# A change to a kernel

A Trainium2 kernel in Tile. Each change is traced through the code before it is run; then its result is given, and at the end why.

## The reference

~~~python
import numpy as np
import jax
import jax.numpy as jnp
def _softmax(x, axis=-1):
    return jax.nn.softmax(x, axis=axis)
def _gelu(x):
    return jax.nn.gelu(x, approximate=True)
def _silu(x):
    return jax.nn.silu(x)
def _sigmoid(x):
    return jax.nn.sigmoid(x)
def _layernorm(x, axis=-1, eps=1e-5):
    m = jnp.mean(x, axis=axis, keepdims=True)
    v = jnp.var(x, axis=axis, keepdims=True)
    return (x - m) / jnp.sqrt(v + eps)
def _scatter_add(tgt, idx, src, axis=0):
    return tgt.at[idx].add(src)
def _segment_sum(src, seg, n):
    return jax.ops.segment_sum(src, seg, n)
kernel_name = 'mk_conv_preact_d2_conv_nchw48_bc757a'
def setup_inputs(seed: int = 0):
    np.random.seed(seed)
    _w = jnp.asarray
    def _rec_inputs():
        import jax
        import jax.numpy as jnp
        _gk = jax.random.key(seed)
        x = -0.0004039 + 1 * jax.random.normal(jax.random.fold_in(_gk, 1), (32, 48, 64, 128), jnp.float32)
        return x
    x = _rec_inputs()
    def _L0_conv_setup():
        import jax, jax.numpy as jnp
        import numpy as np
        B, C, H, W = (32, 48, 64, 128)
        K = 5
        def _conv1d(x, w, b):
            y = jax.lax.conv_general_dilated(x, w, window_strides=(1,), padding=[(2, 2)], dimension_numbers=('NCH', 'OIH', 'NCH'))
            return y + b[None, :, None]
        key = jax.random.key(seed)
        ks = jax.random.split(key, 7)
        s = 0.02
        return {'x': jax.random.normal(ks[0], (B, C, H, W), dtype=jnp.float32), 'down_w': jax.random.normal(ks[1], (C, C, K), dtype=jnp.float32) * s, 'down_b': jax.random.normal(ks[2], (C,), dtype=jnp.float32) * s, 'right_w': jax.random.normal(ks[3], (C, C, K), dtype=jnp.float32) * s, 'right_b': jax.random.normal(ks[4], (C,), dtype=jnp.float32) * s, 'left_w': jax.random.normal(ks[5], (C, C, K), dtype=jnp.float32) * s, 'left_b': jax.random.normal(ks[6], (C,), dtype=jnp.float32) * s}
    _L0_conv_all = _L0_conv_setup()
    _L0_conv_in = {k: v for k, v in _L0_conv_all.items() if k in ('down_w', 'down_b', 'right_w', 'right_b', 'left_w', 'left_b', )}
    del _L0_conv_all
    def _L1_conv_setup():
        import jax, jax.numpy as jnp
        import numpy as np
        B, C, H, W = (32, 48, 64, 128)
        K = 5
        def _conv1d(x, w, b):
            y = jax.lax.conv_general_dilated(x, w, window_strides=(1,), padding=[(2, 2)], dimension_numbers=('NCH', 'OIH', 'NCH'))
            return y + b[None, :, None]
        key = jax.random.key(seed)
        ks = jax.random.split(key, 7)
        s = 0.02
        return {'x': jax.random.normal(ks[0], (B, C, H, W), dtype=jnp.float32), 'down_w': jax.random.normal(ks[1], (C, C, K), dtype=jnp.float32) * s, 'down_b': jax.random.normal(ks[2], (C,), dtype=jnp.float32) * s, 'right_w': jax.random.normal(ks[3], (C, C, K), dtype=jnp.float32) * s, 'right_b': jax.random.normal(ks[4], (C,), dtype=jnp.float32) * s, 'left_w': jax.random.normal(ks[5], (C, C, K), dtype=jnp.float32) * s, 'left_b': jax.random.normal(ks[6], (C,), dtype=jnp.float32) * s}
    _L1_conv_all = _L1_conv_setup()
    _L1_conv_in = {k: v for k, v in _L1_conv_all.items() if k in ('down_w', 'down_b', 'right_w', 'right_b', 'left_w', 'left_b', )}
    del _L1_conv_all
    return {
        "x": x,
        "L0_conv_down_w": _L0_conv_in["down_w"],
        "L0_conv_down_b": _L0_conv_in["down_b"],
        "L0_conv_right_w": _L0_conv_in["right_w"],
        "L0_conv_right_b": _L0_conv_in["right_b"],
        "L0_conv_left_w": _L0_conv_in["left_w"],
        "L0_conv_left_b": _L0_conv_in["left_b"],
        "L1_conv_down_w": _L1_conv_in["down_w"],
        "L1_conv_down_b": _L1_conv_in["down_b"],
        "L1_conv_right_w": _L1_conv_in["right_w"],
        "L1_conv_right_b": _L1_conv_in["right_b"],
        "L1_conv_left_w": _L1_conv_in["left_w"],
        "L1_conv_left_b": _L1_conv_in["left_b"],
    }
def reference(x, L0_conv_down_w, L0_conv_down_b, L0_conv_right_w, L0_conv_right_b, L0_conv_left_w, L0_conv_left_b, L1_conv_down_w, L1_conv_down_b, L1_conv_right_w, L1_conv_right_b, L1_conv_left_w, L1_conv_left_b):
    import jax
    import jax.numpy as jnp
    def _L0_conv_ref(x, down_w, down_b, right_w, right_b, left_w, left_b):
        import jax, jax.numpy as jnp
        import numpy as np
        B, C, H, W = (32, 48, 64, 128)
        K = 5
        def _conv1d(x, w, b):
            y = jax.lax.conv_general_dilated(x, w, window_strides=(1,), padding=[(2, 2)], dimension_numbers=('NCH', 'OIH', 'NCH'))
            return y + b[None, :, None]
        Bb, Cc, Hh, Ww = x.shape
        def step(w, b):
            def f(carry, inp):
                nxt = inp + _conv1d(carry, w, b)
                return (nxt, nxt)
            return f
        xs = jnp.moveaxis(x, 2, 0)
        d0 = xs[0]
        _, d_rest = jax.lax.scan(step(down_w, down_b), d0, xs[1:])
        D = jnp.concatenate([d0[None], d_rest], 0)
        seq = jnp.concatenate([D[Hh - 3::-1], D[Hh - 1:Hh]], 0)
        u0 = D[Hh - 1]
        _, u_rest = jax.lax.scan(step(down_w, down_b), u0, seq)
        U = jnp.concatenate([u0[None], u_rest], 0)[::-1]
        ws = jnp.moveaxis(jnp.moveaxis(U, 0, 2), 3, 0)
        r0 = ws[0]
        _, r_rest = jax.lax.scan(step(right_w, right_b), r0, ws[1:])
        R = jnp.concatenate([r0[None], r_rest], 0)
        l0 = R[Ww - 1]
        _, l_rest = jax.lax.scan(step(left_w, left_b), l0, R[Ww - 2::-1])
        L = jnp.concatenate([l0[None], l_rest], 0)[::-1]
        return jnp.moveaxis(L, 0, 3)
    def _L1_conv_ref(x, down_w, down_b, right_w, right_b, left_w, left_b):
        import jax, jax.numpy as jnp
        import numpy as np
        B, C, H, W = (32, 48, 64, 128)
        K = 5
        def _conv1d(x, w, b):
            y = jax.lax.conv_general_dilated(x, w, window_strides=(1,), padding=[(2, 2)], dimension_numbers=('NCH', 'OIH', 'NCH'))
            return y + b[None, :, None]
        Bb, Cc, Hh, Ww = x.shape
        def step(w, b):
            def f(carry, inp):
                nxt = inp + _conv1d(carry, w, b)
                return (nxt, nxt)
            return f
        xs = jnp.moveaxis(x, 2, 0)
        d0 = xs[0]
        _, d_rest = jax.lax.scan(step(down_w, down_b), d0, xs[1:])
        D = jnp.concatenate([d0[None], d_rest], 0)
        seq = jnp.concatenate([D[Hh - 3::-1], D[Hh - 1:Hh]], 0)
        u0 = D[Hh - 1]
        _, u_rest = jax.lax.scan(step(down_w, down_b), u0, seq)
        U = jnp.concatenate([u0[None], u_rest], 0)[::-1]
        ws = jnp.moveaxis(jnp.moveaxis(U, 0, 2), 3, 0)
        r0 = ws[0]
        _, r_rest = jax.lax.scan(step(right_w, right_b), r0, ws[1:])
        R = jnp.concatenate([r0[None], r_rest], 0)
        l0 = R[Ww - 1]
        _, l_rest = jax.lax.scan(step(left_w, left_b), l0, R[Ww - 2::-1])
        L = jnp.concatenate([l0[None], l_rest], 0)[::-1]
        return jnp.moveaxis(L, 0, 3)
    def _gn(v, G=16, eps=1e-5):
        B_, C_, H_, W_ = v.shape
        g = v.reshape(B_, G, C_ // G, H_, W_)
        m = jnp.mean(g, axis=(2, 3, 4), keepdims=True)
        s = jnp.var(g, axis=(2, 3, 4), keepdims=True)
        return ((g - m) / jnp.sqrt(s + eps)).reshape(v.shape)
    def _ln_c(v, eps=1e-6):
        m = jnp.mean(v, axis=1, keepdims=True)
        s = jnp.var(v, axis=1, keepdims=True)
        return (v - m) / jnp.sqrt(s + eps)
    def _ln_t(v, eps=1e-5):
        m = jnp.mean(v, axis=-1, keepdims=True)
        s = jnp.var(v, axis=-1, keepdims=True)
        return (v - m) / jnp.sqrt(s + eps)
    def _to_tokens(v):
        B_, C_, H_, W_ = v.shape
        return v.reshape(B_, C_, H_ * W_).transpose(0, 2, 1)
    def _from_tokens(t, like):
        B_, C_, H_, W_ = like.shape
        return t.transpose(0, 2, 1).reshape(B_, C_, H_, W_)
    x = x + _L0_conv_ref(_gn(x), L0_conv_down_w, L0_conv_down_b, L0_conv_right_w, L0_conv_right_b, L0_conv_left_w, L0_conv_left_b)
    x = x + _L1_conv_ref(_gn(x), L1_conv_down_w, L1_conv_down_b, L1_conv_right_w, L1_conv_right_b, L1_conv_left_w, L1_conv_left_b)
    return x
~~~

## The kernel

This version passes the check below. Parts that the changes do not touch are left out, as marked.

~~~python
from contextlib import ExitStack
import concourse.bass as bass
import concourse.tile as tile
from concourse import mybir
from concourse._compat import with_exitstack
F32 = mybir.dt.float32
AF = mybir.ActivationFunctionType
ALU = mybir.AluOpType
C = 48
ODD = 64
P = ODD + C
TAPS = 5
GROUPS = 16
GN_EPS = 1e-5
SIDES = (slice(0, C), slice(ODD, ODD + C))
GB = 8
E8 = 8
FULL = 128
NG = E8 * C // FULL
NQ = 4
LOAD = 16
DOWN, RIGHT, LEFT = range(3)
PIECES = (
# ... lines 24 to 34 left out
PRODUCTS = (
# ... lines 36 to 45 left out
PHASES = (
# ... lines 47 to 60 left out
def kernel_body(
    ctx: ExitStack,
    tc: tile.TileContext,
    x: bass.AP,
    w: bass.AP,
# ... lines 66 to 68 left out
):
    nc = tc.nc
    B, _, H, W = x.shape
    NK = W // E8
    NH = H // E8
    KQ = NK // NQ
    WQ = W // NQ
    N = NK * GB
    RUN = KQ * GB
    LINE = E8 * RUN
    UNIT = NH * LINE
    SLOT = 2 * NG * UNIT
    HALF = H // 2
    NGRP = B // GB
    BN = 512
    NBN = H * W // (2 * BN)
    CHANNEL = H * W * GB
    PAD = 1024
    assert N == FULL and SLOT == NG * HALF * N and SLOT == 6 * UNIT
    cpool = ctx.enter_context(tc.tile_pool(name="cpool", bufs=1))
    stat_pool = ctx.enter_context(tc.tile_pool(name="stat", bufs=1))
    dram = ctx.enter_context(tc.tile_pool(name="dram", bufs=1, space=bass.MemoryType.DRAM))
    ps_step = ctx.enter_context(
        tc.tile_pool(name="ps_step", bufs=1, space=bass.MemoryType.PSUM)
    )
    ps_rows = ctx.enter_context(
        tc.tile_pool(name="ps_rows", bufs=1, space=bass.MemoryType.PSUM)
    )
    ps_stat = ctx.enter_context(
        tc.tile_pool(name="ps_stat", bufs=1, space=bass.MemoryType.PSUM)
    )
    def const(shape, name):
        return cpool.tile(shape, F32, tag=name, name=name)
    arena = const([FULL, 3 * SLOT + 4 * UNIT], "arena")
    slot = [arena[:, i * SLOT : (i + 1) * SLOT] for i in range(3)]
    stage = arena[:, 3 * SLOT :].rearrange("p (i n) -> p i n", i=4)
    wt = {k: const([FULL, NG, NG * FULL], f"w{k}") for k in ("right", "left")}
    downs = const([FULL, 2, NG, NG * FULL], "downs")
    wt |= {f"down{i}": downs[:, i] for i in range(2)}
    bd = const([FULL, NG, 2, 3], "bd")
    mask_sb = const([P, P], "mask_sb")
    maskp = const([P, NG, FULL], "maskp")
    mask_in = const([FULL, NG, P], "mask_in")
    last = const([FULL, NG * N], "last")
    junk = const([FULL, BN], "junk")
    def kept(name):
        return [
            dram.tile([C, CHANNEL + PAD], F32, tag=f"{name}{g}", name=f"{name}{g}")[:, 0:CHANNEL]
            for g in range(NGRP)
        ]
    source = [kept("xin"), kept("mid")]
    ups = [kept("upa"), kept("upb")]
    taps = [
        [dram.tile([C, TAPS, C], F32, tag=f"taps{i}{j}", name=f"taps{i}{j}") for j in range(3)]
        for i in range(2)
    ]
    spill = [
        dram.tile([2 * NG, FULL, UNIT], F32, tag=f"spill{i}", name=f"spill{i}")
        for i in range(4)
    ]
    HELD = (2, 1, 0)
    held = {
        j: dram.tile([C, 2 * CHANNEL // NQ], F32, tag=f"held{j}", name=f"held{j}") for j in HELD
    }
    def by_row(t, e, h0, h1):
        t = t.rearrange("c (i q a e n) -> e a c i q n", i=E8, q=NQ, a=NH, e=E8)[e, h0 // E8]
        return t[:, h0 % E8 : h0 % E8 + h1 - h0].rearrange("c i q n -> c (i q) n")
    def lines(t, h0, h1):
        t = t.rearrange("c (i q a n) -> a c i q n", i=E8, q=NQ, a=NH)[h0 // E8]
        return t[:, h0 % E8 : h0 % E8 + h1 - h0].rearrange("c i q n -> c (i q) n")
    def by_col(t, e, j):
        return t.rearrange("c (i q n) -> i q c n", i=E8, q=NQ)[e, j]
    def dma(dst, src, queue=None):
        (queue or nc.sync).dma_start(dst, src)
    tail = {}
    def in_order(fn, *args):
        traced = nc.cur_bb.bb.instructions
        n = len(traced)
        fn(*args)
        for ins in traced[n:]:
            if ins.engine in tail:
                tc.add_manual_dep(
                    ins,
                    tail[ins.engine].name,
                    mybir.DependencyInfo(
                        mybir.DependencyClass.NoSync, mybir.DependencyReason.DATA
                    ),
                    reason="in_order",
                )
            tail[ins.engine] = ins
    def pieces(o):
        return [(e, c0, c1, p0) for e, c0, c1, g, p0 in PIECES if g == o]
    coeffs = {}
    def slots(k):
        return (0, 1, 2) if k % 2 == 0 else (2, 1, 0)
    def load_weights(key: str, layer: int, way: int, dma=dma):
        t = taps[layer][way]
        for j in range(TAPS):
            d, si = divmod(TAPS - 1 - j, 2)
            dma(t[:, j], w[SIDES[si], layer, way, d, SIDES[0]])
        nc.gpsimd.memset(wt[key], 0.0)
        for e, c0, c1, i, p0 in PIECES:
            to = C * (e - TAPS // 2) - FULL * (i - 1)
            dma(
                wt[key][p0 : p0 + c1 - c0, i, to : to + TAPS * C],
                t[c0:c1].rearrange("c k m -> c (k m)"),
            )
    def load_constants(dma):
        dma(mask_sb, mask)
        for e, c0, c1, o, p0 in PIECES:
            dma(bd[p0 : p0 + c1 - c0, o], bias[c0:c1])
            dma(mask_in[p0 : p0 + c1 - c0, o], mask[c0:c1])
    def spread_masks():
        for e, c0, c1, o, p0 in PIECES:
            nc.gpsimd.tensor_copy(maskp[:, o, p0 : p0 + c1 - c0], mask_sb[:, c0:c1])
        nc.gpsimd.tensor_scalar(mask_in, mask_in, 2.0 / E8, None, ALU.mult)
    def stat_tile(shape, name, key):
        return stat_pool.tile(shape, F32, tag=name, name=f"{name}_{key}")
    def scaling(key, layer, g, averages, masks):
        n = len(masks)
        yield from averages(key)
        mean_p, var_p = averages.result
        def average(ps, rhs):
            for i in range(n):
                nc.tensor.matmul(ps, masks[i], rhs[:, i], start=i == 0, stop=i == n - 1)
        def expand(ps, rhs):
            for o in range(NG):
                nc.tensor.matmul(ps[:, o], maskp[:, o], rhs, start=True, stop=True)
        def small(name):
            return stat_tile([FULL, NG, GB], name, key)
        ps = ps_stat.tile([FULL, 2 * NG + 2, GB], F32, tag="ps_stat", name=f"ps_{key}")
        average(ps[0:P, 0], mean_p)
        yield
        mean_c = stat_tile([P, GB], "mean_c", key)
        nc.vector.tensor_copy(mean_c, ps[0:P, 0])
        yield
        expand(ps[:, 1 : 1 + NG], mean_c)
        yield
        mean = small("mean")
        nc.vector.tensor_copy(mean, ps[:, 1 : 1 + NG])
        at = mean if n > 1 else mean_c.unsqueeze(1)
        np_ = FULL if n > 1 else P
        spare = small("dev")
        dev = spare[0:np_, 0:n]
        nc.vector.tensor_tensor(dev, mean_p, at, ALU.subtract)
        nc.vector.tensor_tensor(dev, dev, dev, ALU.mult)
        nc.vector.tensor_tensor(dev, dev, var_p, ALU.add)
        yield
        average(ps[0:P, 1 + NG], dev)
        yield
        var_c = stat_tile([P, GB], "var_c", key)
        nc.vector.tensor_copy(var_c, ps[0:P, 1 + NG])
        yield
        expand(ps[:, 2 + NG :], var_c)
        yield
        var = small("var")
        nc.vector.tensor_scalar(var, ps[:, 2 + NG :], GN_EPS, None, ALU.add)
        std = small("std")
        nc.scalar.activation(std, var, AF.Sqrt)
        yield
        yield
        r0 = std
        nc.vector.reciprocal(r0, std)
        t0 = spare
        nc.vector.tensor_tensor(t0, var, r0, ALU.mult)
        nc.vector.tensor_tensor(t0, t0, r0, ALU.mult)
        yield
        nc.vector.tensor_scalar(t0, t0, -0.5, 1.5, ALU.mult, ALU.add)
        scale, offset = (
            stat_pool.tile(
                [FULL, NG, GB], F32, tag=f"{t}{layer}{g}", name=f"{t}{layer}{g}"
            )
            for t in ("scale", "offset")
        )
        nc.vector.tensor_tensor(scale, r0, t0, ALU.mult)
        nc.vector.scalar_tensor_tensor(offset, mean, -1.0, scale, ALU.mult, ALU.mult)
        coeffs[layer, g] = scale, offset
    class InputStats:
        def __init__(self, key, nv):
            self.nv = nv
            if nv:
                self.st = stat_tile([P, nv, NBN * 6], "bn", key)
            if nv < GB:
                self.sum, self.neg, self.dev2 = (
                    stat_tile([P, GB, NBN], f"{n}_x", key)[:, nv:] for n in ("sum", "neg", "dev2")
                )
        def take(self, i, nat, b):
            for n in range(nat.shape[-1] // BN):
                at = slice(6 * (i + n), 6 * (i + n + 1))
                nc.vector.bn_stats(self.st[:, b, at], nat[:, b, n * BN : (n + 1) * BN])
# ... lines 259 to 310 left out
        def __init__(self, key):
            self.st = stat_tile([FULL, NG * GB, NQ * 6], "bn", key)
        def take(self, j, g, nat, b):
            view = nat.rearrange("p (n b) -> p b n", b=GB)
            nc.vector.bn_stats(self.st[:, g * GB + b, 6 * j : 6 * (j + 1)], view[:, b])
        def __call__(self, key):
            mv = stat_tile([FULL, NG, GB, 2], "mv_r", key)
            for g in range(NG):
                for b in range(GB):
                    nc.vector.bn_aggr(mv[:, g, b], self.st[:, g * GB + b])
                yield
            self.result = mv[:, :, :, 0], mv[:, :, :, 1]
    class ResultStatsA:
        def __init__(self, key):
            self.sum, self.neg, self.dev2 = (
                stat_tile([FULL, NG * GB, NQ], n, key) for n in ("sum", "neg", "dev2")
            )
# ... lines 328 to 346 left out
        def __call__(self, key):
# ... lines 348 to 353 left out
            nc.vector.tensor_tensor(
                dev, dev, mean.unsqueeze(2).to_broadcast([FULL, NG * GB, NQ]), ALU.add
            )
            nc.vector.tensor_tensor(dev, dev, dev, ALU.mult)
            yield
            nc.vector.scalar_tensor_tensor(
                dev, self.dev2, 1.0 / n, dev, ALU.mult, ALU.add
            )
            var = stat_tile([FULL, NG * GB], "var_r", key)
            nc.vector.tensor_reduce(var, dev, mybir.AxisListType.X, ALU.add)
            nc.vector.tensor_scalar(var, var, 1.0 / NQ, None, ALU.mult)
            yield
            self.result = tuple(t.rearrange("p (g b) -> p g b", g=NG) for t in (mean, var))
    x_masks = [mask_sb]
    r_masks = [mask_in[:, g] for g in range(NG)]
    def take_in(g, h0, nat):
        n = nat.shape[-1] // W
        for s in range(2):
            h = h0 + s * n
            if n < E8:
                dma(
                    nat[SIDES[s]],
                    x[g * GB : (g + 1) * GB, :, h : h + n].rearrange("b c h w -> c b (h w)"),
                )
            else:
                for b in range(GB):
                    take_batch(g, b, h, s, nat)
    def take_batch(g, b, h, s, nat):
        n = nat.shape[-1] // W
        dma(nat[SIDES[s], b], x[g * GB + b, :, h : h + n].rearrange("c h w -> c (h w)"))
    def permute(nat, r0, perm, engines):
        rows = perm.shape[-1] // (W * GB)
        src = nat.rearrange("p b (r q k e) -> p r q e k b", q=NQ, k=KQ, e=E8)
        dst = perm.rearrange("p (r q e k b) -> p r q e k b", r=rows, q=NQ, e=E8, b=GB)
        for i in range(rows * NQ):
            r, q = divmod(i, NQ)
            eng = engines[i * len(engines) // (rows * NQ)]
            copy = eng.copy if eng is nc.scalar else eng.tensor_copy
            copy(dst[:, r, q], src[:, r0 + r, q])
    def put_out(g, h, perm, stride):
        n = perm.shape[-1] // (W * GB)
        for s in range(2):
            dma(
                lines(source[0][g], h + s * stride, h + s * stride + n),
                perm[SIDES[s]].rearrange("p (m n) -> p m n", n=LINE),
            )
    def row_views(k):
        return [slot[i].rearrange("p (o h n) -> p o h n", o=NG, h=HALF) for i in slots(k)]
    def row(k, h):
        return row_views(k)[h // HALF][:, :, h % HALF]
    def move_rows(k, h0, h1, to_dram):
        _, layer, g = PHASES[k]
        view = row_views(k)[h0 // HALF]
        t = (ups if to_dram else source)[layer][g]
        for h in range(h0, h1, E8):
            end = min(h1, h + E8)
            for o in range(NG):
                for e, c0, c1, p0 in pieces(o):
                    here = view[p0 : p0 + c1 - c0, o, h % HALF : h % HALF + end - h]
                    here = here.rearrange("p h (q n) -> p (h q) n", q=NQ)
                    there = by_row(t, e, h, end)[c0:c1]
                    if to_dram:
                        dma(there, here)
                    else:
                        dma(here, there)
    def scale_rows(k, h0, h1):
        _, layer, g = PHASES[k]
        scale, offset = coeffs[layer, g]
        view = row_views(k)[h0 // HALF][:, :, h0 % HALF : h0 % HALF + h1 - h0]
        view = view.rearrange("p o h (k b) -> p o b h k", b=GB)
        for b in range(GB):
            for o in range(NG):
                args = view[:, o, b], scale[:, o, b : b + 1], offset[:, o, b : b + 1]
                nc.scalar.activation(
                    args[0], args[0], AF.Identity, bias=args[2], scale=args[1]
                )
    def scale_at_once(k, h0, h1, eng):
        _, layer, g = PHASES[k]
        view = row_views(k)[h0 // HALF][:, :, h0 % HALF : h0 % HALF + h1 - h0]
        view = view.rearrange("p o h (k b) -> p o (h k) b", b=GB)
        for t, op in zip(coeffs[layer, g], (ALU.mult, ALU.add)):
            t = t.unsqueeze(2).to_broadcast([FULL, NG, (h1 - h0) * NK, GB])
            eng.tensor_tensor(view, view, t, op)
    UNITS = [(g, half) for g in range(NG) for half in range(2)]
    def quarter(k, j):
        return slot[slots(k)[j % 3]].rearrange("p (o s n) -> p s o n", s=2, o=NG)
    def load_unit(k, j, i, a0=0, a1=NH, e0=0, e1=E8, queue=None):
        _, layer, pair = PHASES[k]
        o, half = UNITS[i]
        part = slice(a0 * LINE, a1 * LINE)
        for e, c0, c1, p0 in pieces(o):
            if not e0 <= e < e1:
                continue
            dma(
                quarter(k, j)[p0 : p0 + c1 - c0, half, o, part],
                by_col(ups[layer][2 * pair + half], e, j)[c0:c1, part],
                queue,
            )
    def spill_unit(k, i, back):
        _, layer, pair = PHASES[k]
        o, half = UNITS[i]
        here, there = quarter(k, 0)[:, half, o], spill[2 * layer + pair][i]
        if back:
            dma(here, there)
        else:
            dma(there, here)
    HH = NH // 2
    def load_residual(k, j, i, nat):
        _, layer, pair = PHASES[k]
        if layer == 0:
            o, half = UNITS[i]
            t = source[0][2 * pair + half]
            for e, c0, c1, p0 in pieces(o):
                dma(nat[p0 : p0 + c1 - c0], by_col(t, e, j)[c0:c1])
            return
        o, r = divmod(i, 2)
        view = nat.rearrange("p (s n) -> p s n", s=2)
        part = slice(r * HH * LINE, (r + 1) * HH * LINE)
        for e, c0, c1, p0 in pieces(o):
            for s in range(2):
                dma(
                    view[p0 : p0 + c1 - c0, s],
                    by_col(source[1][2 * pair + s], e, j)[c0:c1, part],
                    nc.scalar,
                )
    def add_residual(k, j, i, nat):
        o, half = UNITS[i]
        unit = quarter(k, j)[:, half, o]
        nc.gpsimd.tensor_tensor(unit, unit, nat, ALU.add)
    def keep_result(k, j, i):
        _, layer, pair = PHASES[k]
        o, half = UNITS[i]
        for e, c0, c1, p0 in pieces(o):
            dma(
                by_col(source[1][2 * pair + half], e, j)[c0:c1],
                quarter(k, j)[p0 : p0 + c1 - c0, half, o],
            )
    def add_permuted(k, j, i, nat, perm, engines):
        o, r = divmod(i, 2)
        res = quarter(k, j)[:, :, o].rearrange(
            "p s (a e k b) -> p a s b k e", a=NH, e=E8, b=GB
        )[:, r * HH : (r + 1) * HH]
        inp = nat.rearrange("p (s a e k b) -> p a s b k e", s=2, a=HH, e=E8, b=GB)
        dst = perm.rearrange("p (a s b k e) -> p a s b k e", a=HH, s=2, b=GB, e=E8)
        for a in range(HH):
            for s in range(2):
                engines[(2 * a + s) % len(engines)].tensor_tensor(
                    dst[:, a, s], res[:, a, s], inp[:, a, s], ALU.add
                )
    def store_result(k, j, i, perm):
        pair = PHASES[k][2]
        o, r = divmod(i, 2)
        both = out[2 * pair * GB : 2 * (pair + 1) * GB]
        dst = both.rearrange("b c (a e) w -> e a c b w", e=E8)[..., j * WQ : (j + 1) * WQ]
        src = perm.rearrange("p (a b n) -> p a b n", a=HH, b=2 * GB)
        for a in range(HH):
            for e, c0, c1, p0 in pieces(o):
                to = nc.sync if a < HH // 2 else nc.scalar
                dma(dst[e, r * HH + a, c0:c1], src[p0 : p0 + c1 - c0, a], to)
    def hold_result(j, i, perm):
        o, r = divmod(i, 2)
        n = 2 * GB * WQ
        dst = held[j].rearrange("c (a e n) -> e c a n", e=E8, n=n)[:, :, r * HH : (r + 1) * HH]
        for e, c0, c1, p0 in pieces(o):
            dma(dst[e, c0:c1], perm[p0 : p0 + c1 - c0].rearrange("p (a n) -> p a n", n=n))
    def let_result(j, b, part):
        src = held[j][part].rearrange("c (h b n) -> b (c h) n", b=2 * GB, n=WQ)
        dst = out[b, part].rearrange("c h w -> (c h) w")
        dma(dst[:, j * WQ : (j + 1) * WQ], src[b])
    def step(key, weights, b_at, src, inp, dst, whole, part):
        ps = [
            ps_step.tile([FULL, N], F32, tag=f"step{o}", name=f"step{o}_{key}")
            for o in range(NG)
        ]
        left = [sum(1 for p in PRODUCTS if p[1] == o) for o in range(NG)]
        seen = [0] * NG
        for i, o, s in PRODUCTS:
            seen[o] += 1
            nc.tensor.matmul(
                part(whole(ps[o]), -s),
                weights[:, i, FULL * (o - NG * s - i + 1) : FULL * (o - NG * s - i + 2)],
                part(src(i), s),
                start=seen[o] == 1,
                stop=seen[o] == left[o],
            )
            if seen[o] == left[o]:
                layer, way = b_at
                nc.vector.scalar_tensor_tensor(
                    dst(o),
                    whole(ps[o]),
                    bd[:, o, layer, way : way + 1],
                    inp(o),
                    ALU.add,
                    ALU.add,
                )
    def row_step(k, h, prev, inp, name):
        _, layer, g = PHASES[k]
        def part(t, s):
            return t[:, max(0, s) * GB : N + min(0, s) * GB]
        step(
            f"{layer}{g}{name}{h}",
            wt[f"down{layer}"],
            (layer, DOWN),
            lambda i: prev[:, i],
            lambda o: inp[:, o],
            lambda o: row(k, h)[:, o],
            lambda ps: ps,
            part,
        )
    def col_step(k, way, v0, v1):
        _, layer, pair = PHASES[k]
        def col(v):
            kb, e = divmod(v, E8)
            j, kk = divmod(kb, KQ)
            view = slot[slots(k)[j % 3]].rearrange(
                "p (o m e k b) -> p o e k m b", o=NG, e=E8, k=KQ, b=GB
            )
            return lambda o: view[:, o, e, kk]
        def part(t, s):
            t = t.rearrange("p (s a) b -> p s a b", s=2)
            return t[:, :, max(0, s) : NH + min(0, s)] if s else t
        step(
            f"{layer}{pair}{'drl'[way]}{v1}",
            wt["right" if way == RIGHT else "left"],
            (layer, way),
            col(v0),
            col(v1),
            col(v1),
            lambda ps: ps.rearrange("p (m b) -> p m b", b=GB),
            part,
        )
    def scans(k):
        if PHASES[k][0] == "rows":
            for h in range(1, H):
                yield lambda h=h: row_step(k, h, row(k, h - 1), row(k, h), "d")
            end = last.rearrange("p (o n) -> p o n", o=NG)
            for h in range(H - 2, -1, -1):
                yield lambda h=h: row_step(
                    k, h, row(k, h + 1), row(k, h - 1) if h else end, "u"
                )
        else:
# ... lines 595 to 599 left out
    def at(t, fn, *args):
        agenda.append((t, len(agenda), fn, args))
    def spread(t, gen, every):
        def go(t):
            if next(gen, "end") != "end":
                at(t + every, go, t + every)
                agenda.sort(key=lambda a: a[:2])
        at(t, go, t)
    def plan_input(g, times, work, lag, nats, perms):
        stats = InputStats(f"x{g}", GB // 2 if g == 1 else 0)
        rows = nats[0].shape[-1] // W
        ahead, pieces_of = len(nats), rows * W // BN
        per = rows * W * GB // perms[0].shape[-1]
        for j, t in enumerate(times):
            nat = nats[j % ahead]
            if j == 0 and g > 1:
                at(t - 7, take_in, g, 0, nat)
            for i in range(per):
                perm, r = perms[i % len(perms)], i * rows // per
                at(t + i * work / per, permute, nat, r, perm, [nc.gpsimd])
                at(t + i * work / per + 4, put_out, g, 2 * rows * j + r, perm, rows)
            for b in range(stats.nv):
                at(t + lag + 1.25 * b, stats.take, pieces_of * j, nat, b)
            at(t + lag, stats.take_others, pieces_of * j, nat)
            if j + ahead < len(times):
                free = t + max(work, lag + 1.25 * stats.nv, 7)
                at(free, take_in, g, 2 * rows * (j + ahead), nat)
        spread(t + work + lag + (0, 0, 8, 5)[g], scaling(f"x{g}", 0, g, stats, x_masks), 1)
    def plan_rows(k, t0, prev):
# ... lines 629 to 642 left out
        for h0, h1 in zip(cuts, cuts[1:]):
            t = t0 + 2 * (H - 1) - h0
            if k == 0:
                t += 24 if h0 >= HALF else 40
            elif not following:
                t = t0 + 92 + 5 * (H - h1) / E8 + (34 if h1 <= HALF else 0)
            at(t, move_rows, k, h0, h1, True)
        at(
            t0 + H - 1,
            nc.gpsimd.tensor_copy,
            last.rearrange("p (o n) -> p o n", o=NG),
            row(k, H - 1),
        )
    def follows(k):
        _, layer, pair = PHASES[k]
        return PHASES[k - 1] == ("rows", layer, 2 * pair + 1)
    def plan_cols(k, t0, prev):
        _, layer, pair = PHASES[k]
        n = 2 * NG
        after = prev == "cols"
        for i in range(n):
            if follows(k) and UNITS[i][1] == 1:
                other = nc.scalar
                at(t0 - 31 + i, load_unit, k, 0, i, 4, NH, 0, E8, other)
                at(t0 - 13 + i, load_unit, k, 0, i, 2, 4, 0, E8, other)
                at(t0 - 6 + i / n, load_unit, k, 0, i, 1, 2, 0, E8, other)
# ... lines 669 to 677 left out
            at(t0 + 50 + 2 * i, load_unit, k, 3, i)
        final = k == len(PHASES) - 1
        left = t0 + W - 1
        end = left + W - 1
        for i in range(n):
            at(left + 64 + 2 * i, spill_unit, k, i, True)
        units = []
        for n_done, j in enumerate((3, 2, 1, 0)):
            every = 4.5
            if j == 0 and PHASES[k + 1 if not final else k][0] == "rows":
                every = 7
            units += [(left + 34 + 32 * n_done + every * i, j, i) for i in range(n)]
        stats = None
        if layer == 0:
            stats = ResultStatsV(f"r{2 * pair}"), ResultStatsA(f"r{2 * pair + 1}")
        tiles = [stage[:, i] for i in range(4)]
        nats, perms = (tiles, None) if layer == 0 else (tiles[0:2], tiles[2:4])
        if layer:
            nats.append(downs.rearrange("p i g n -> p (i g n)")[:, 0:UNIT])
        ahead = len(nats)
        for u, (t, j, i) in enumerate(units):
            nat = nats[u % ahead]
            o, half = UNITS[i]
            if u < ahead:
                at(left + 16, load_residual, k, j, i, nat)
            elif not (final and j == 0):
                at(units[u - ahead][0] + (3 if layer == 0 else 4.9), load_residual, k, j, i, nat)
            if layer == 0:
                at(t, add_residual, k, j, i, nat)
                at(t + 4, keep_result, k, j, i)
                unit = quarter(k, j)[:, half, o]
                if half == 0:
                    for b in range(GB):
                        at(t + 5 + b, stats[0].take, j, o, unit, b)
                else:
                    at(t + 1, stats[1].take, j, o, unit)
            elif not (final and j == 0):
                perm = perms[u % 2]
                at(t, add_permuted, k, j, i, nat, perm, [nc.gpsimd])
                if final or j not in held:
                    at(t + 5, store_result, k, j, i, perm)
                else:
                    at(t + 5, hold_result, j, i, perm)
        if layer == 0:
            t = units[-1][0] + 14
            g = 2 * pair
            spread(t, scaling(f"r{g}", 1, g, stats[0], r_masks), 1)
            spread(t + 20, scaling(f"r{g + 1}", 1, g + 1, stats[1], r_masks), 1)
        if layer and not final:
            for n in range(len(HELD) * 4 * GB):
                n_done, i = divmod(n, 4 * GB)
                part = slice(i % 2 * C // 2, (i % 2 + 1) * C // 2)
                at(end + 63 + 0.95 * n, let_result, HELD[n_done], i // 2, part)
        if final:
            at(left + 97, last_loads, k)
            at(end + 4, last_results, k)
    def last_tiles(k):
        s = slot[slots(k)[2]].rearrange("p (i n) -> p i n", i=2 * NG)
        return [s[:, i] for i in range(2 * NG)]
    def last_loads(k):
        for i, nat in enumerate(last_tiles(k)):
            load_residual(k, 0, i, nat)
    def last_results(k):
        for i, nat in enumerate(last_tiles(k)):
            o, r = divmod(i, 2)
            part = slice(r * HH * LINE, (r + 1) * HH * LINE)
            unit = quarter(k, 0)[:, :, o, part]
            nat = nat.rearrange("p (s n) -> p s n", s=2)
            nc.vector.tensor_tensor(unit, unit, nat, ALU.add)
            src = unit.rearrange("p s (a e k b) -> p a s b k e", a=HH, e=E8, b=GB)
            perm = stage[:, i % 4]
            dst = perm.rearrange("p (a s b k e) -> p a s b k e", a=HH, s=2, b=GB, e=E8)
            for a in range(HH):
                for s in range(2):
                    eng = (nc.scalar, nc.gpsimd, nc.vector)[(2 * a + s) % 8 % 3]
                    copy = eng.copy if eng is nc.scalar else eng.tensor_copy
                    copy(dst[:, a, s], src[:, a, s])
            store_result(k, 0, i, perm)
    starts = [0]
    for kind, *_ in PHASES:
        starts.append(starts[-1] + 2 * ((H if kind == "rows" else W) - 1))
    for k, (kind, layer, _) in enumerate(PHASES):
        (plan_rows if kind == "rows" else plan_cols)(k, starts[k], PHASES[k - 1][0])
    def wide_nat(i0, n):
        return arena[0:P, i0 : i0 + GB * n * W].rearrange("p (b m) -> p b m", b=GB)
    tiles = [stage[0:P, i] for i in range(4)]
    nats1 = [wide_nat(2 * SLOT + i * UNIT * 4, 8) for i in range(2)]
    plan_input(1, [starts[0] + 38 + 13 * j for j in range(4)], 11, 5, nats1, tiles[2:4])
    nats = [wide_nat(3 * SLOT, 4)]
    times = [starts[2] + 16 + 13.5 * j for j in range(8)]
    plan_input(2, times, 6, 6, nats, tiles[2:4])
    times = [t + 15 * j for t in (starts[3] + 42, starts[4] + 24) for j in range(4)]
    plan_input(3, times, 6, 7, nats, tiles[2:4])
    def more_weights(key, layer, way):
        load_weights(key, layer, way)
    at(starts[1] + 20, more_weights, "right", 0, RIGHT)
    at(starts[1] + 24, more_weights, "left", 0, LEFT)
    at(starts[3] + 10, more_weights, "down1", 1, DOWN)
    at(starts[7] + 50, more_weights, "right", 1, RIGHT)
    at(starts[7] + 54, more_weights, "left", 1, LEFT)
    def first_group():
        later = []
        def hold(dst, src):
            later.append((dst, src))
        def let_go(n):
            for _ in range(min(n, len(later))):
                dma(*later.pop(0))
        spare = {k: wt[k].rearrange("p i n -> p (i n)") for k in ("down1", "right", "left")}
        to_row = [spare["right"][0:C, i * FULL : (i + 1) * FULL] for i in range(9)]
        to_row += [spare["left"][0:C, 0:FULL]]
        one = last[0:C, 0 : C + 1]
        ident = dram.tile([C, C + 1], F32, tag="ident", name="ident")
        square = ident.rearrange("c n -> (c n)")[0 : C * C].rearrange("(c n) -> c n", n=C)
        def make_ident():
            nc.vector.memset(one, 0.0)
            nc.vector.memset(spare["right"], 0.0)
            nc.vector.memset(spare["left"], 0.0)
            dma(ident, one)
            nc.vector.memset(one[:, 0:1], 1.0)
            dma(ident[:, 0:1], one[:, 0:1])
            for m, (e, c0, c1, o, p0) in zip(to_row, PIECES):
                hold(m[c0:c1, p0 : p0 + c1 - c0], square[c0:c1, c0:c1])
        rows = HALF // 2
        parts = [wide_nat(SLOT + i * 2 * HALF * N * 2, rows) for i in range(2)]
        for b in range(2 * GB):
            i, b = divmod(b, GB)
            (nc.vector if b % 2 else nc.gpsimd).memset(parts[i][32:64, b], 0.0)
        def take(i, b):
            for s in range(2):
                take_batch(0, b, i * HALF + s * rows, s, parts[i])
        stats = InputStats("x0", GB)
        perms = [spare["down1"][0:P, 0 : W * GB]]
        perms += [row_views(0)[0][0:P, o, 24:32].rearrange("p h n -> p (h n)") for o in range(NG)]
        more = [spare[k][0:P, 0 : W * GB] for k in ("down1", "right", "left")]
        more += [slot[2][0:P, i * W * GB : (i + 1) * W * GB] for i in range(4)]
        def permute_row(i, r, *engines):
            ring = more if i else perms
            permute(parts[i], r, ring[r % len(ring)], engines)
        def put_row(i, r):
            ring = more if i else perms
            put_out(0, i * HALF + r, ring[r % len(ring)], rows)
        def rows_by_product(h0, n):
            src = parts[0][0:C].rearrange("p b (r k e) -> p e r k b", k=NK, e=E8)
            for o in range(NG):
                ps = ps_rows.tile([FULL, n * N], F32, tag=f"rows{o}", name=f"rows{o}_{h0}")
                mine = [(e, m) for m, (e, _, _, g, _) in zip(to_row, PIECES) if g == o]
                for i, (e, m) in enumerate(mine):
                    nc.tensor.matmul(
                        ps.rearrange("p (r k b) -> p r k b", r=n, b=GB),
                        m,
                        src[:, e, h0 : h0 + n],
                        start=i == 0,
                        stop=i == len(mine) - 1,
                    )
                nc.scalar.copy(
                    row_views(0)[0][:, o, h0 : h0 + n],
                    ps.rearrange("p (r n) -> p r n", n=N),
# ... lines 835 to 848 left out
        for r in range(8, 12):
            permute_row(0, r, nc.gpsimd, nc.scalar)
        for r in range(8, 12):
            put_row(0, r)
# ... lines 853 to 897 left out
    def catch_up(t):
        while agenda and agenda[0][0] <= t:
            _, _, fn, args = agenda.pop(0)
            in_order(fn, *args)
# ... lines 902 to 907 left out
_WAYS = ("down", "right", "left")
# ... lines 909 to 911 left out
    for layer in range(2):
# ... lines 913 to 923 left out
def _group_mask(np):
    group = np.full(P, -1)
    for s in SIDES:
        group[s] = np.arange(C) // (C // GROUPS)
    same = (group[:, None] == group[None, :]) & (group[:, None] >= 0)
    return np.where(same, np.float32(GROUPS / (2 * C)), np.float32(0))
def kernel(**inputs):
# ... lines 931 to 937 left out
    args = [
        nc.dram_tensor(name, a.shape, mybir.dt.from_np(a.dtype), kind="ExternalInput").ap()
        for name, a in arrays.items()
    ]
    args.append(nc.dram_tensor("out_0", x.shape, F32, kind="ExternalOutput").ap())
# ... lines 943 to 947 left out
~~~

## The check

Each version is built for the chip and then run in the instruction-level simulator with its race detector on. The run must end, and the outputs must be finite and agree with the reference within bounds. A version can fail by a data race, a semaphore race, a deadlock, NaN or inf, wrong values, a read of memory that it has not written, or a refusal by the build. The simulator fills memory that was never written with NaN and refuses most reads of bytes that still belong to an earlier tile. Tile gives a tile its slot at its first write; tiles of one tag take their slots in the order in which the code first writes them, while other ready work may be reordered; a deadlock over slots is found when the kernel is built.

## Change 1, to the kernel above

~~~diff
--- before.py
+++ after.py
@@ -128,7 +128,9 @@
     ]
     HELD = (2, 1, 0)
     held = {
-        j: dram.tile([C, 2 * CHANNEL // NQ], F32, tag=f"held{j}", name=f"held{j}") for j in HELD
+        (j, half): dram.tile([E8 * C, UNIT], F32, tag=f"held{j}{half}", name=f"held{j}{half}")
+        for j in HELD
+        for half in range(2)
     }
     def by_row(t, e, h0, h1):
         t = t.rearrange("c (i q a e n) -> e a c i q n", i=E8, q=NQ, a=NH, e=E8)[e, h0 // E8]
@@ -457,25 +459,12 @@
             dma(here, there)
         else:
             dma(there, here)
-    HH = NH // 2
     def load_residual(k, j, i, nat):
         _, layer, pair = PHASES[k]
-        if layer == 0:
-            o, half = UNITS[i]
-            t = source[0][2 * pair + half]
-            for e, c0, c1, p0 in pieces(o):
-                dma(nat[p0 : p0 + c1 - c0], by_col(t, e, j)[c0:c1])
-            return
-        o, r = divmod(i, 2)
-        view = nat.rearrange("p (s n) -> p s n", s=2)
-        part = slice(r * HH * LINE, (r + 1) * HH * LINE)
+        o, half = UNITS[i]
+        t = source[layer][2 * pair + half]
         for e, c0, c1, p0 in pieces(o):
-            for s in range(2):
-                dma(
-                    view[p0 : p0 + c1 - c0, s],
-                    by_col(source[1][2 * pair + s], e, j)[c0:c1, part],
-                    nc.scalar,
-                )
+            dma(nat[p0 : p0 + c1 - c0], by_col(t, e, j)[c0:c1], nc.scalar if layer else None)
     def add_residual(k, j, i, nat):
         o, half = UNITS[i]
         unit = quarter(k, j)[:, half, o]
@@ -488,38 +477,31 @@
                 by_col(source[1][2 * pair + half], e, j)[c0:c1],
                 quarter(k, j)[p0 : p0 + c1 - c0, half, o],
             )
-    def add_permuted(k, j, i, nat, perm, engines):
-        o, r = divmod(i, 2)
-        res = quarter(k, j)[:, :, o].rearrange(
-            "p s (a e k b) -> p a s b k e", a=NH, e=E8, b=GB
-        )[:, r * HH : (r + 1) * HH]
-        inp = nat.rearrange("p (s a e k b) -> p a s b k e", s=2, a=HH, e=E8, b=GB)
-        dst = perm.rearrange("p (a s b k e) -> p a s b k e", a=HH, s=2, b=GB, e=E8)
-        for a in range(HH):
-            for s in range(2):
-                engines[(2 * a + s) % len(engines)].tensor_tensor(
-                    dst[:, a, s], res[:, a, s], inp[:, a, s], ALU.add
-                )
+    def by_image(t):
+        return t.rearrange("p (a e k b) -> p a b k e", a=NH, e=E8, b=GB)
+    def by_w(t):
+        return t.rearrange("p (a b k e) -> p a b k e", a=NH, b=GB, e=E8)
+    def add_permuted(k, j, i, nat, perm):
+        o, half = UNITS[i]
+        res = by_image(quarter(k, j)[:, half, o])
+        for a in range(NH):
+            nc.gpsimd.tensor_tensor(by_w(perm)[:, a], res[:, a], by_image(nat)[:, a], ALU.add)
+    def in_output(j, g, e):
+        t = out[g * GB : (g + 1) * GB].rearrange("b c (a e) w -> e (c a) b w", e=E8)
+        return t[e, :, :, j * WQ : (j + 1) * WQ]
     def store_result(k, j, i, perm):
         pair = PHASES[k][2]
-        o, r = divmod(i, 2)
-        both = out[2 * pair * GB : 2 * (pair + 1) * GB]
-        dst = both.rearrange("b c (a e) w -> e a c b w", e=E8)[..., j * WQ : (j + 1) * WQ]
-        src = perm.rearrange("p (a b n) -> p a b n", a=HH, b=2 * GB)
-        for a in range(HH):
-            for e, c0, c1, p0 in pieces(o):
-                to = nc.sync if a < HH // 2 else nc.scalar
-                dma(dst[e, r * HH + a, c0:c1], src[p0 : p0 + c1 - c0, a], to)
+        o, half = UNITS[i]
+        for e, c0, c1, p0 in pieces(o):
+            dst = in_output(j, 2 * pair + half, e)[c0 * NH : c1 * NH]
+            src = perm[p0 : p0 + c1 - c0].rearrange("p (a b n) -> p a b n", a=NH, b=GB)
+            dma(dst.rearrange("(c a) b n -> c a b n", a=NH), src)
     def hold_result(j, i, perm):
-        o, r = divmod(i, 2)
-        n = 2 * GB * WQ
-        dst = held[j].rearrange("c (a e n) -> e c a n", e=E8, n=n)[:, :, r * HH : (r + 1) * HH]
-        for e, c0, c1, p0 in pieces(o):
-            dma(dst[e, c0:c1], perm[p0 : p0 + c1 - c0].rearrange("p (a n) -> p a n", n=n))
-    def let_result(j, b, part):
-        src = held[j][part].rearrange("c (h b n) -> b (c h) n", b=2 * GB, n=WQ)
-        dst = out[b, part].rearrange("c h w -> (c h) w")
-        dma(dst[:, j * WQ : (j + 1) * WQ], src[b])
+        o, half = UNITS[i]
+        dma(held[j, half][o * FULL : (o + 1) * FULL], perm, nc.scalar)
+    def let_result(j, half, e):
+        src = held[j, half][e * C : (e + 1) * C].rearrange("c (a b n) -> (c a) b n", a=NH, b=GB)
+        dma(in_output(j, half, e), src)
     def step(key, weights, b_at, src, inp, dst, whole, part):
         ps = [
             ps_step.tile([FULL, N], F32, tag=f"step{o}", name=f"step{o}_{key}")
@@ -713,7 +695,7 @@
                     at(t + 1, stats[1].take, j, o, unit)
             elif not (final and j == 0):
                 perm = perms[u % 2]
-                at(t, add_permuted, k, j, i, nat, perm, [nc.gpsimd])
+                at(t, add_permuted, k, j, i, nat, perm)
                 if final or j not in held:
                     at(t + 5, store_result, k, j, i, perm)
                 else:
@@ -723,11 +705,12 @@
             g = 2 * pair
             spread(t, scaling(f"r{g}", 1, g, stats[0], r_masks), 1)
             spread(t + 20, scaling(f"r{g + 1}", 1, g + 1, stats[1], r_masks), 1)
+        if layer:
+            at(left + 10, nc.scalar.copy, junk[:, 0:1], quarter(k, 3)[:, 0, 0, RUN - 1 : RUN])
         if layer and not final:
-            for n in range(len(HELD) * 4 * GB):
-                n_done, i = divmod(n, 4 * GB)
-                part = slice(i % 2 * C // 2, (i % 2 + 1) * C // 2)
-                at(end + 63 + 0.95 * n, let_result, HELD[n_done], i // 2, part)
+            todo = [(j, half, e) for j in HELD for half in range(2) for e in range(E8)]
+            for n, what in enumerate(todo):
+                at(end + 63 + 1.9 * n, let_result, *what)
         if final:
             at(left + 97, last_loads, k)
             at(end + 4, last_results, k)
@@ -739,19 +722,14 @@
             load_residual(k, 0, i, nat)
     def last_results(k):
         for i, nat in enumerate(last_tiles(k)):
-            o, r = divmod(i, 2)
-            part = slice(r * HH * LINE, (r + 1) * HH * LINE)
-            unit = quarter(k, 0)[:, :, o, part]
-            nat = nat.rearrange("p (s n) -> p s n", s=2)
+            o, half = UNITS[i]
+            unit = quarter(k, 0)[:, half, o]
             nc.vector.tensor_tensor(unit, unit, nat, ALU.add)
-            src = unit.rearrange("p s (a e k b) -> p a s b k e", a=HH, e=E8, b=GB)
             perm = stage[:, i % 4]
-            dst = perm.rearrange("p (a s b k e) -> p a s b k e", a=HH, s=2, b=GB, e=E8)
-            for a in range(HH):
-                for s in range(2):
-                    eng = (nc.scalar, nc.gpsimd, nc.vector)[(2 * a + s) % 8 % 3]
-                    copy = eng.copy if eng is nc.scalar else eng.tensor_copy
-                    copy(dst[:, a, s], src[:, a, s])
+            for a in range(NH):
+                eng = (nc.scalar, nc.gpsimd, nc.vector)[a % 3]
+                copy = eng.copy if eng is nc.scalar else eng.tensor_copy
+                copy(by_w(perm)[:, a], by_image(unit)[:, a])
             store_result(k, 0, i, perm)
     starts = [0]
     for kind, *_ in PHASES:
~~~

### Trace

1. Hunks in order.
- `held`: six DRAM tiles `[E8*C, UNIT]`, tags `held{j}{half}`, in place of three.
- `load_residual`: one path for both layers, unit = `(o, half)`; layer 1 on `nc.scalar`; `HH` removed.
- `by_image`, `by_w`, `add_permuted` (GpSimd, 8 ops), `in_output`, `store_result`, `hold_result`, `let_result` rewritten; they touch `perm` (stage 2, 3), `held`, `out`.
- Call of `add_permuted` loses its `engines` argument.
- New ScalarE copy into `junk[:, 0:1]`; `let_result` schedule of 48 calls, 1.9 apart.
- `last_results`: unit per `(o, half)`, 8 copies on three engines.

2. Constants. NK=16, NH=8, KQ=4, WQ=32, RUN=32, LINE=256, UNIT=2048, NG=3, CHANNEL=65536. `held`: 384 × 2048 = 786432 elements per (j, half). The old tile held 48 × 32768 = 1572864, two halves, so the totals agree. `PIECES` is left out; `first_group` zips it with ten `to_row` views. A flat row index e·48+c cut at 128 and 256 gives 8+2 = 10 pieces, which agrees with that count. `load_weights` confirms it: `to = C*(e-2) - FULL*(i-1)` and the slice starting at `FULL*(o-i+1)` put output column m at flat index 128·o+m = 48·e' + c. So partition p of group o carries flat index 128·o+p = 48·e+c.

3. `load_residual`. `by_col(t, e, j)[c0:c1]` has shape [c, 65536/32 = 2048]; `nat[p0:...]` is [c, 2048]. For layer 1 the source is `source[1][2*pair+half]`, written by `keep_result` with the same `by_col` view from `quarter(k,j)[.., half, o]`. The residual thus has the layout of the unit. The pieces of o cover all 128 partitions, so `nat` is fully written. Timings and the `nats` ring are unchanged. The DMA count drops by half.

4. `add_permuted`. A unit's free layout in `col_step` is (m=(s a), e, k, b), so per half (a, e_w, k, b) = 8·8·4·8 = 2048, matching `by_image`. For a=0, 3, 7: `res[:, a]` is [128, b, k, e] with steps 1, 8, 32; `by_w(perm)[:, a]` is contiguous (b, k, e), with w within the quarter = 8k+e. This is three free dims, SBUF only, on GpSimd. All 2048 elements of `perm` are written. Eight ops per call, as before (HH·2 = 8).

5. `hold_result`. `held[j, half][o*128:(o+1)*128]` ← `perm` [128, 2048]: row = flat index 48·e+c. For o = 0, 1, 2 rows 0..383 are all written. Both sides have two dims with 8 KiB runs.

6. `let_result`. Rows e·48..e·48+48, viewed as (c a) b n: c step 2048, a step 256 count 8, so (c a) merges to step 256, count 384; b step 32, n 32. The destination `in_output(j, half, e)`: c step H·W = 8192, a step 8·128 = 1024 count 8, so 8192 = 8·1024 and (c a) merges; b step 393216, n step 1 count 32. Both sides are [384, 8, 32], three dims. Is g = `half` the right group? The old code wrote `out[b, part]` with b = i//2 in 0..15, so the non-final layer-1 phase is pair 0, and groups 0 and 1 are batches 0..15. Coverage is 3 × 2 × 8 = 48 calls.

Is each read traced after its write? `end = left+127`. The j=0 units start at left+34+96+every·i, with the last at most left+165, and the hold follows 5 later at left+170 = end+43. The first `let_result` is at end+63, later than every hold. The last call is at end+63+1.9·47 = end+152.3; the old last call was at end+63+0.95·95 = end+153.25, so the span fits within the old one. Tile tracks the write and the read on the same DRAM tile.

7. `store_result` shapes. `dst` = [c, a, b, n] with steps 8192, 1024, 393216, 1 and counts (c, 8, 8, 32). `src` = [p, a, b, n] with p on partitions, and a, b, n contiguous as one run of 2048. The indices are right: h = 8a+e, batch = g·8+b, w = 32j+n. It is used for j=3 in the non-final phase and for all j in the final one.

Can this be expressed as one DMA? The DRAM side merges to three dims, (c a), b, n. The SBUF side keeps the partition as its own dim, since a step along the free dim does not reach another partition; the Trainium skill, "SBUF — State Buffer", states that partitions come from dim 0, and its DMA page says the same for DMA patterns. A common shape for both sides therefore needs four dims: c (partition boundary), a (DRAM step 1024), b (step 393216), n. No pair merges on both sides: c·a fails in SBUF, a·b fails in DRAM (1024 ≠ 8·393216), and b·n fails in DRAM (393216 ≠ 32).

The DMAs of the passing code that appear in full all have three dims. The old `store_result` looped `for a in range(HH)` to issue [c, b, n]. `move_rows` merges `(h q)`, and `take_in` merges `(h w)` or splits by batch. `hold_result` used [c, a, n]. The new store is the only DMA with four irreducible dims. The Trainium skill does not say how many dims a DMA pattern may carry. The descriptor count is small: up to 48·64 runs of 128 B. The two sides need not share one shape if the generator walks each side separately; each then has at most three dims (DRAM) and two (SBUF). The question stays open.

8. New ScalarE copy. It reads `quarter(k,3)[:, 0, 0, 31:32]`, slot `slots(k)[0]`, which `load_unit(k, 3, i)` fills at t0+50+2i, before left+10 = t0+137. All partitions of o=0 are loaded. The output `junk[:, 0:1]` is a scratch constant tile, and Tile orders writes to it. Element 31 is a=0, e=0, k=3, b=7, column v=120, which the left scan rewrites at about left+7; the copy is traced after that. It holds the ScalarE queue until then, ahead of the loads at left+16. It depends only on earlier-traced work, so no cycle forms.

9. `last_results`. `nat` is [128, 2048] from `last_tiles`, loaded by step 3's path, and `unit` is [128, 2048]; both start at partition 0. The copies for a=0..7 rotate over scalar, gpsimd and vector and fill `perm` completely with three free dims. `stage[:, i % 4]` is reused at i=4, 5 after the store reads it, an order Tile tracks. `HH` has no remaining use in the printed lines; plan_cols, plan_rows and first_group are partly left out.

10. Weighing. Layouts, indices, coverage and ordering close in steps 2 to 6, 8 and 9, so no race, unwritten read or wrong value follows from the printed lines. The riskiest new access is the four-dim DMA in `store_result`. The passing code consistently splits or merges to three dims, and the line `dma(dst.rearrange("(c a) b n -> c a b n", a=NH), src)` cannot be reduced to three shared dims. A refusal there would come at build time, ahead of anything else. No line closes it, so the forecast is a refusal by the build, with a pass as the alternative.

Verdict before the run: the build refuses it (chance of passing: 42 in 100).

### Result

The version produced NaN or inf.

~~~text
NonfiniteError: held20_108 has 98304 nan elements, 100%
~~~

## Trying a fix

The message says that all 98304 elements read from `held20` are NaN; the suffix 108 is no count in the printed code. 98304 is 48 · 2048, the slice `held[j, half][e * C : (e + 1) * C]` that `let_result` reads, and j=2, half=0 comes first in `todo`. The change keyed the dictionary `held` by `(j, half)`, but plan_cols still tests `if final or j not in held:` with an integer j. That integer is never a key, so every unit goes to `store_result` and `hold_result` is never traced. The `let_result` calls still are, and copy memory that was never written. The test has to be true again exactly for the quarters outside `HELD`. `HELD` also drives `todo`, so testing it keeps holds and lets matched and leaves the new tiles alone. No other printed line tests membership in `held`.

~~~diff
--- before.py
+++ after.py
@@ -697,5 +697,5 @@
                 perm = perms[u % 2]
                 at(t, add_permuted, k, j, i, nat, perm)
-                if final or j not in held:
+                if final or j not in HELD:
                     at(t + 5, store_result, k, j, i, perm)
                 else:
~~~

For j = 2, 1, 0 in the non-final phase, `hold_result` now runs six times per quarter and fills 3 · 128 = 384 rows of both halves before the first `let_result`, at end+63 against end+43 at the latest. The four-dimensional store has already got through the build. The newly traced holds are plain [128, 2048] copies on the scalar queue. What remains is the final phase's values and the ordering of those holds; both look sound, so a pass is likely. Chance of passing: 90 in 100.

The patched version passed the check.

The pass confirms that the membership test was the fault, and that the newly traced holds, the lets and the final phase's values agree with the reference. The patch cures the fault, gives up no part of the change and adds no wait beyond what the holds need. "every unit goes to `store_result`" is too wide: layer 0 units take `keep_result`. The other hunks were not tested one by one, and the patched version was not run on a chip.

## Why change 1 failed

The rule comes from the code alone: a membership test on a dict compares with its keys, and an integer never equals a tuple. In the passing kernel the keys of `held` were the integers of `HELD`, so `j not in held` and the schedule of `let_result` named the same quarters, and each let had its holds.

The other hunks reshape the held data to 384 × 2048 elements per tile, written as 3 blocks of 128 rows and read as 8 blocks of 48 in the same row order, so with the holds traced each let reads bytes that a hold wrote.

A chip would be harmed by the failing version too (not run): the 48 DMAs would copy stale DRAM bytes over results already stored in `out`, for batches 0 to 15 and columns 0 to 95.

The trace in hindsight. Step 2 compared only the sizes of `held` ("so the totals agree") and did not follow the new key type to the other uses of the name. Step 6 asked "Is each read traced after its write?" and compared agenda times, assuming that `hold_result` is scheduled at all. The line `if final or j not in held:` stands in the diff, directly below the changed `add_permuted` call; evaluating it for `j` = 2 against the tuple keys would have shown the write missing.

Step 7's "used for j=3 in the non-final phase" is false of the failing version, since all four `j` take the store there. Step 5's "rows 0..383 are all written" is false for the same reason: the indices in `hold_result` are right, but no call of it is traced. Step 10's "no race, unwritten read or wrong value" falls with them.

The forecast rested on the four-dim DMA in `store_result`, and the trace named no rule against it. Step 7's "all have three dims" is also false, since `dma(mask_sb, mask)` has two. The build accepted the store, and the patched version keeps it unchanged.

To carry over. When a change alters the keys of a dict, check every remaining use of that name, membership tests included. Before comparing the times of a write and a read, evaluate the branch that schedules the write.
